# A change to a kernel

A Trainium2 kernel in raw Bass. Each change is traced through the code before it is run; then its result is given, and at the end why.

## The inputs

From the reference program:

~~~python
kernel_name = 'mk_xattn_ffn_d1_seqx_r4_45d182'
~~~

The reference program's inputs, by name, type and shape:

~~~text
x: float32 [32, 128, 256]
ctx_2048: float32 [32, 128, 512]
mask_BxS2_fk1: float32 [32, 128]
L0_xattn_W_src: float32 [512, 512]
L0_xattn_b_src: float32 [512]
L0_xattn_W_tgt: float32 [256, 256]
L0_xattn_b_tgt: float32 [256]
L0_xattn_W_out: float32 [256, 512]
L0_xattn_b_out: float32 [256]
L0_ffn_w1_w: float32 [1024, 256]
L0_ffn_w1_s: float32 [1024]
L0_ffn_w2_w: float32 [1024, 256]
L0_ffn_w2_s: float32 [1024]
L0_ffn_h1_w: float32 [1024, 1024]
L0_ffn_h1_s: float32 [1024]
L0_ffn_h2_w: float32 [1024, 1024]
L0_ffn_h2_s: float32 [1024]
L0_ffn_w3_w: float32 [256, 1024]
L0_ffn_w3_s: float32 [256]
~~~

## The kernel

This version passes the check below. Parts that the changes do not touch are left out, as marked.

~~~python
import numpy as np
import concourse.bass as bass
from concourse import mybir
from contextlib import ExitStack
F32, F32R, I32 = mybir.dt.float32, mybir.dt.float32r, mybir.dt.int32
U16, BF16 = mybir.dt.uint16, mybir.dt.bfloat16
ALU, ACT, AX = mybir.AluOpType, mybir.ActivationFunctionType, mybir.AxisListType
P = 128
B, D, DC, HID = 32, 256, 512, 1024
HEADS, DH = 8, 32
NB = 2
T = NB * P
TILES = B // NB
KD, KC, KH = D // P, DC // P, HID // P
ROWS = P // DH
SCALE = 1.0 / float(np.sqrt(DH))
EPS = 1e-5
CH = 1024
CHUNKS = 2 * KD + 2 * KH + KH * D // CH
EARLY = 2 * KD
WARM = 8
PAD = 8
MASKED = -3.0e38
PER = dict(
# ... lines 25 to 28 left out
    scores_done=1, masked=2, max_ready=2, negmax_ready=2, exp_ready=2, recip=2, probs_ready=2,
    pb_ready=2, p_written=16, p_loaded=64, av_done=2, upd_ready=2,
    o_done=2, x1_ready=2, stats2=4, veps2=2, rstd2=2, xn2_ready=2, x2t_done=2, x2hi_ready=2, x2_ready=2,
    gate_done=4, up_done=4, sil_ready=8, g_ready=8, mid_done=8, gelu_ready=16,
    hi_ready=12, h_ready=12, out_done=2, scaled=1, y_ready=2, stored=16,
)
def program(nc, x, ctxT, mask_row, mask_col, wsT, wvT, wtT, woT, first_rows, second_rows, x_mask_1, w1T, w2T, h1T, h2T,
            w3T, out):
    st = ExitStack()
    with st:
        def sb(name, shape, dt=F32):
            return st.enter_context(nc.sbuf_tensor(name, shape, dt))
        def with_raw(name, k, m):
            at_byte = -(-nc.sbuf_base // 32) * 32
            rounded = sb(name, [P, k, m], F32R)
            return rounded, nc.alloc_sbuf_tensor_at(name + "_raw", [P, k, m], F32, offset=at_byte)
        W1, W1_raw = with_raw("W1", KD, HID)
        W2, W2_raw = with_raw("W2", KD, HID)
# ... lines 47 to 49 left out
        WK, WV = sb("WK", [P, KC, D]), sb("WV", [P, KC, D])
        WQ, WO = sb("WQ", [P, KD, D]), sb("WO", [P, 2 * KD, D])
        NC = 2 * KD + NB + 4 * KH
        firsts = sb("firsts", [P, NC + T + D])
        bcols, mcol_0, scols = firsts[:, 0:2 * KD], firsts[:, 2 * KD:2 * KD + NB], firsts[:, 2 * KD + NB:NC]
        mrow, bv_bc = firsts[:, NC:NC + T], firsts[:, NC + T:]
        seconds = sb("seconds", [P, 2 * D])
        bo_bc, s3_bc = seconds[:, 0:D], seconds[:, D:]
        ident = sb("ident", [P, P])
        neg_half = sb("neg_half", [P, NB])
        act_set = sb("act_set", [P, 1])
        low_bits, low_most, most = sb("low_bits", [P, CHUNKS]), sb("low_most", [P, 2]), sb("most", [1, 2])
        at_byte = -(-nc.sbuf_base // 32) * 32
        look_out = sb("look_out", [P, 2, CH], BF16)
        xt2 = nc.alloc_sbuf_tensor_at("xt2", [P, ROWS, KD, NB, DH], F32, offset=at_byte)
        x2T = nc.alloc_sbuf_tensor_at("x2T", [P, ROWS, KD, NB, DH], F32, offset=at_byte + CH * 2)
        flag = sb("flag", [1, 2], I32)
        x_in, xb, cT = sb("x_in", [P, NB, D]), sb("xb", [P, NB, D]), sb("cT", [P, KC, T])
        mcol, mbias = sb("mcol", [P, NB]), sb("mbias", [P, T])
        st1, mv1 = sb("st1", [P, NB, 6]), sb("mv1", [P, NB, 2])
        ve1, rs1 = sb("ve1", [P, NB]), sb("rs1", [P, NB])
        st2, mv2 = sb("st2", [P, NB, 6]), sb("mv2", [P, NB, 2])
        ve2, rs2 = sb("ve2", [P, NB]), sb("rs2", [P, NB])
        xn, xnT, xnO = sb("xn", [P, NB, D]), sb("xnT", [P, KD, T]), sb("xnO", [P, KD, T])
        kT, qT = sb("kT", [P, KD, T]), sb("qT", [P, KD, T])
        vb, v = sb("vb", [P, NB, D]), sb("v", [P, NB, D])
        pr = [sb(f"pr{j}", [P, ROWS, KD, P]) for j in range(NB)]
        mx, nmx, den, rden = (sb(n, [P, NB, HEADS]) for n in ("mx", "nmx", "den", "rden"))
        pb = [sb(f"pb{j}", [P, ROWS, HEADS * DH]) for j in range(NB)]
        upd = sb("upd", [P, NB, KD, P])
        p_dram = [nc.dram_tensor(f"p_dram{j}", (ROWS, P, HEADS * DH), F32, kind="Internal").ap() for j in range(NB)]
        pT = [pr[j][:].rearrange("p r c s -> p (r c s)").rearrange("p (t h b) -> p t h b", t=ROWS, h=HEADS)
              for j in range(NB)]
        x_dram = nc.dram_tensor("x_dram", (ROWS, P, KD * NB * DH), F32, kind="Internal").ap()
        x2_dram = nc.dram_tensor("x2_dram", (ROWS, P, KD * NB * DH), F32, kind="Internal").ap()
        def turned(buf):
            return buf[:].rearrange("p c t -> p (c t)").rearrange("p (a c j i) -> p a c j i", a=ROWS, c=KD, j=NB)
        x1, res, xn2 = sb("x1", [P, NB, D]), sb("res", [P, NB, D]), sb("xn2", [P, NB, D])
        sb("pad", [P, PAD])
        x2h, x2l = sb("x2h", [P, KD, T], F32R), sb("x2l", [P, KD, T], F32R)
        hAh, hAl = sb("hAh", [P, KH, T], F32R), sb("hAl", [P, KH, T], F32R)
        hBh, tile1_home = with_raw("hBh", KH, T)
        hBl = sb("hBl", [P, KH, T], F32R)
        g, sil = sb("g", [P, 2, 2, T]), sb("sil", [P, 4, T])
        y = sb("y", [P, NB, D])
        xt = sb("xt", [P, ROWS, KD, NB, DH])
        cT_1 = tile1_home[:, 0:KC, :]
        x_in_1 = tile1_home[:, KC:KC + NB * D // T, :]
        mrow_1 = tile1_home[:, KC + NB * D // T, :]
        def cT_of(a):
            return cT_1 if isinstance(a, int) and a == 1 else cT[:]
        def x_of(a):
            return x_in_1 if isinstance(a, int) and a == 1 else x_in[:]
        def mrow_of(a):
            return mrow_1 if isinstance(a, int) and a == 1 else mrow
        F = [st.enter_context(nc.psum_tensor(f"F{i}", [P, 2, T], F32)) for i in range(2)]
        G = [st.enter_context(nc.psum_tensor(f"G{i}", [P, 2 * T], F32)) for i in range(2)]
        S = st.enter_context(nc.psum_tensor("S", [P, ROWS, NB, KD, P], F32))
        def s_bank(r):
            return S[:, r].rearrange("p j c s -> p (j c s)")
        def f_bank(i):
            return F[i][:].rearrange("p h t -> p (h t)")
        p_banks = [[s_bank(0), s_bank(1)], [f_bank(0), s_bank(1)]]
        tail_banks = [s_bank(2), s_bank(3)]
        o_banks = [G[0][:], s_bank(0)]
        def xt_bank(a):
            return f_bank(0) if isinstance(a, int) and a == 1 else G[0][:]
        def q_bank(a):
            return s_bank(1) if isinstance(a, int) and a == 1 else G[0][:]
        def k_part(a, c):
            return s_bank(c)[:, 0:T] if isinstance(a, int) and a == 0 else G[1][:, c * T:(c + 1) * T]
        def q_part(a, c):
            return f_bank(1)[:, 0:T] if isinstance(a, int) and a == 0 and c == 1 else q_bank(a)[:, c * T:(c + 1) * T]
        def v_bank(a):
            return f_bank(a) if isinstance(a, int) and a < 2 else G[1][:]
        def gate_banks(q):
            if q % 2:
                return F[0][:], F[1][:]
            return G[0][:].rearrange("p (h t) -> p h t", h=2), G[1][:].rearrange("p (h t) -> p h t", h=2)
        def mid_bank(f, q):
            if q in (6, 10) and isinstance(f, int) and (f == TILES - 1 or f in (0, TILES - 2) and q == 6):
                return G[0][:].rearrange("p (h t) -> p h t", h=2)
            if q == 8 and isinstance(f, int) and f == 0:
                return G[0][:].rearrange("p (h t) -> p h t", h=2)
            return F[q % 2][:]
        def o_bank(a, j):
            if isinstance(a, int) and a == 1:
                return F[0][:, 0, :] if j else G[1][:, 0:D]
            return G[1][:, j * D:(j + 1) * D]
        def sem(name):
            return st.enter_context(nc.semaphore(name))
        x_loaded = sem("x_loaded")
        x_loaded_1 = sem("x_loaded_1")
        ctx_loaded = sem("ctx_loaded")
        ctx_loaded_1 = sem("ctx_loaded_1")
        mrow_loaded = sem("mrow_loaded")
        mcol_loaded = sem("mcol_loaded")
        xn_ready = sem("xn_ready")
        xt_ready = sem("xt_ready")
        x_written = sem("x_written")
        xT_loaded = sem("xT_loaded")
        xt2_ready = sem("xt2_ready")
        x2_written = sem("x2_written")
        x2T_loaded = sem("x2T_loaded")
        mask_bias_ready = sem("mask_bias_ready")
        stats1 = sem("stats1")
        veps1 = sem("veps1")
        rstd1 = sem("rstd1")
        xb_ready = sem("xb_ready")
        res_ready = sem("res_ready")
        xt_done = sem("xt_done")
        k_done = sem("k_done")
        q_done = sem("q_done")
        v_done = sem("v_done")
        xnT_ready = sem("xnT_ready")
        xnO_ready = sem("xnO_ready")
        kT_ready = sem("kT_ready")
        qT_ready = sem("qT_ready")
        vb_ready = sem("vb_ready")
        v_ready = sem("v_ready")
        scores_done = sem("scores_done")
        masked = sem("masked")
        max_ready = sem("max_ready")
        negmax_ready = sem("negmax_ready")
        exp_ready = sem("exp_ready")
        recip = sem("recip")
        probs_ready = sem("probs_ready")
        q_first_done = sem("q_first_done")
        first_masked = sem("first_masked")
        first_max = sem("first_max")
        first_negmax = sem("first_negmax")
        first_exp = sem("first_exp")
        first_recip = sem("first_recip")
        first_probs = sem("first_probs")
        pt_done = sem("pt_done")
        ptA_ready = sem("ptA_ready")
        ptV_ready = sem("ptV_ready")
        pb_ready = sem("pb_ready")
        p_written = [sem(f"p_written{j}") for j in range(NB)]
        p_loaded = [sem(f"p_loaded{j}") for j in range(NB)]
        av_done = sem("av_done")
        upd_ready = sem("upd_ready")
        o_done = sem("o_done")
        x1_ready = sem("x1_ready")
        stats2 = sem("stats2")
        veps2 = sem("veps2")
        rstd2 = sem("rstd2")
        xn2_ready = sem("xn2_ready")
        x2t_done = sem("x2t_done")
        x2hi_ready = sem("x2hi_ready")
        x2_ready = sem("x2_ready")
        gate_done = sem("gate_done")
        up_done = sem("up_done")
        sil_ready = sem("sil_ready")
        g_ready = sem("g_ready")
        mid_done = sem("mid_done")
        gelu_ready = sem("gelu_ready")
        hi_ready = sem("hi_ready")
        h_ready = sem("h_ready")
        out_done = sem("out_done")
        y_ready = sem("y_ready")
        scaled = [sem(f"scaled{j}") for j in range(2)]
        stored = [sem(f"stored{j}") for j in range(2)]
        consts_ready = sem("consts_ready")
        cleared = sem("cleared")
        act_set_ready = sem("act_set_ready")
        k_step_loaded = [sem(f"k_step_loaded{k}") for k in range(KC)]
        wq_loaded = sem("wq_loaded")
        wv_loaded = sem("wv_loaded")
        wo_loaded = sem("wo_loaded")
        firsts_loaded = sem("firsts_loaded")
        seconds_loaded = sem("seconds_loaded")
        chunk_loaded = [sem(f"chunk_loaded{n}") for n in range(CHUNKS)]
        chunk_cast = sem("chunk_cast")
        raw_loaded = sem("raw_loaded")
# ... lines 225 to 231 left out
        def at(name, tile, k):
            value = tile * PER[name] + k
            return max(value, 0) if isinstance(value, int) else value
        big = ((w1T, W1_raw, W1), (w2T, W2_raw, W2), (h1T, H1_raw, H1), (h2T, H2_raw, H2), (w3T, W3_raw, W3))
        chunks = [(src[:, k:k + CH // W.shape[2], :], raw[:, k:k + CH // W.shape[2], :], W[:, k:k + CH // W.shape[2], :])
# ... lines 237 to 240 left out
        def wait_x(engine, a):
            if isinstance(a, int) and a == 1:
                engine.wait_ge(x_loaded_1, 16)
            else:
                engine.wait_ge(x_loaded, 16 if isinstance(a, int) and a == 0 else at("x_loaded", a - 1, 16))
        def wait_ctx(engine, a):
            if isinstance(a, int) and a == 0:
                for k in range(KC):
                    engine.wait_ge(k_step_loaded[k], 32)
            elif isinstance(a, int) and a == 1:
                engine.wait_ge(ctx_loaded_1, 16)
            else:
                engine.wait_ge(ctx_loaded, at("ctx_loaded", a - 2, 16))
        def wait_mrow(engine, a):
            if isinstance(a, int) and a == 0:
                engine.wait_ge(firsts_loaded, 16)
            elif isinstance(a, int) and a == 1:
                engine.wait_ge(x_loaded_1, 16)
            else:
                engine.wait_ge(mrow_loaded, at("mrow_loaded", a - 2, 16))
        def low_halves(n):
            return chunks[n][1].bitcast(U16).rearrange("p k (m two) -> p (k m) two", two=2)[:, :, 0]
        block = st.enter_context(nc.Block())
        @block.sync
        def _(sp):
            def load_ctx(m):
                sp.wait_ge(v_done, at("v_done", m - 1, 1))
                sp.dma_start(cT[:], ctxT[bass.ds(m, 1)].rearrange("o p n -> (o p) n")).then_inc(ctx_loaded, 16)
            def load_mask_row(m):
                last = 0 if isinstance(m, int) and m == 2 else m - 1
                sp.wait_ge(kT_ready, at("kT_ready", last, 2))
                sp.wait_ge(qT_ready, at("qT_ready", last, 2))
                sp.wait_ge(mask_bias_ready, at("mask_bias_ready", last, 1))
                sp.dma_start(mrow, mask_row[bass.ds(m, 1)].broadcast_to([P, T])).then_inc(mrow_loaded, 16)
            def load_mask_col(m):
                sp.wait_ge(v_ready, at("v_ready", m - 1, 2))
                sp.dma_start(mcol[:], mask_col[bass.ds(m, 1)].rearrange("o p n -> (o p) n")).then_inc(mcol_loaded, 16)
            def load_x(m):
                last = 0 if isinstance(m, int) and m == 2 else m - 1
                sp.wait_ge(xn_ready, at("xn_ready", last, 2))
                sp.wait_ge(xb_ready, at("xb_ready", last, 2))
                sp.dma_start(x_in[:], x[bass.ds(m, 1)].rearrange("o p n -> (o p) n")).then_inc(x_loaded, 16)
            def write_p(a, j):
                sp.wait_ge(pb_ready, at("pb_ready", a - 1, j + 1))
                sp.dma_start(p_dram[j].rearrange("s p n -> p s n"), pb[j][:]).then_inc(p_written[j], 16)
            def read_p(a, j):
                sp.wait_ge(p_written[j], at("p_written", a - 1, 16))
                for s in range(ROWS):
                    sp.dma_start(pr[j][s * DH:(s + 1) * DH].rearrange("p r c s -> p (r c s)").rearrange("p (t n) -> p t n", t=ROWS),
                                 p_dram[j][s].rearrange("(t a) n -> a t n", a=DH)).then_inc(p_loaded[j], 16)
            def turn_x(m):
                sp.wait_ge(xt_ready, at("xt_ready", m - 3, 2))
# ... lines 293 to 298 left out
                for q in range(ROWS):
                    sp.dma_start(xnT[q * DH:(q + 1) * DH].rearrange("p c t -> p (c t)").rearrange("p (a n) -> p a n", a=ROWS),
                                 x_dram[q].rearrange("(a b) n -> b a n", b=DH)).then_inc(xT_loaded, 16)
            def turn_x2(a):
                sp.wait_ge(xt2_ready, at("xt2_ready", a - 1, 2))
# ... lines 304 to 308 left out
                for q in range(ROWS):
                    sp.dma_start(x2T[q * DH:(q + 1) * DH].rearrange("p a c j i -> p a (c j i)"),
                                 x2_dram[q].rearrange("(a b) n -> b a n", b=DH)).then_inc(x2T_loaded, 16)
            def store(f):
                for j in range(NB):
                    sp.wait_ge(y_ready, at("y_ready", f, j + 1))
                    sp.dma_start(out[bass.ds(f * NB + j, 1)].rearrange("o p n -> (o p) n"),
                                 y[:, j, :]).then_inc(stored[j], 16)
# ... lines 317 to 333 left out
            def load_chunks(ns):
                for n in ns:
                    src, raw, _ = chunks[n]
                    sp.dma_start(raw, src).then_inc(chunk_loaded[n], 16)
# ... lines 338 to 390 left out
        def _(pe):
# ... lines 392 to 403 left out
            def project_k_0(ks):
                for k in ks:
                    pe.wait_ge(k_step_loaded[k], 32)
                    for c in range(KD):
                        ins = mm(k_part(0, c), WK[:, k, c * P:(c + 1) * P], cT[:, k, :], start=k == 0, stop=k == KC - 1)
                        if k == KC - 1:
                            ins.then_inc(k_done, 1)
# ... lines 411 to 420 left out
            def project_q(a, cs=range(KD), ks=range(KD)):
# ... lines 422 to 430 left out
                for c in cs:
                    to = q_part(a, c)
                    for k in ks:
                        if by_dma:
                            ins = mm(to.rearrange("p (j a i) -> p j a i", j=NB, a=ROWS), WQ[:, k, c * P:(c + 1) * P],
                                     turned(xnT)[:, :, k].rearrange("p a j i -> p j a i"), start=k == 0, stop=k == KD - 1)
                        else:
                            ins = mm(to, WQ[:, k, c * P:(c + 1) * P], xnT[:, k, :], start=k == 0, stop=k == KD - 1)
                    if c == 0 and isinstance(a, int) and a == 0:
                        ins.then_inc(q_first_done, 1)
                if cs[-1] == KD - 1 and ks[-1] == KD - 1:
                    ins.then_inc(q_done, 1)
            def project_v(a, js=range(NB)):
                pe.wait_ge(wv_loaded, 16)
                wait_ctx(pe, a)
                if isinstance(a, int) and a == 1:
                    pe.wait_ge(qT_ready, at("qT_ready", 0, 2))
                elif not isinstance(a, int) or a > 1:
                    pe.wait_ge(kT_ready, at("kT_ready", a, 2))
                for j in js:
                    for k in range(KC):
                        ins = mm(v_bank(a)[:, j * D:(j + 1) * D], cT_of(a)[:, k, j * P:(j + 1) * P], WV[:, k, :],
                                 start=k == 0, stop=k == KC - 1)
                if js[-1] == NB - 1:
                    ins.then_inc(v_done, 1)
            def scores(a):
                pe.wait_ge(masked, at("masked", a - 1, 2))
                if isinstance(a, int) and a == 1:
                    pe.wait_ge(x2_ready, at("x2_ready", 0, 2))
                    pe.wait_ge(qT_ready, at("qT_ready", 1, 2))
                for c in range(KD):
                    pe.wait_ge(kT_ready, at("kT_ready", a, c + 1))
                    pe.wait_ge(qT_ready, at("qT_ready", a, c + 1))
                    for j in range(NB):
                        for r in range(ROWS):
                            rows = slice(r * DH, (r + 1) * DH)
                            ins = mm(S[:, r, j, c, :], qT[rows, c, j * P:(j + 1) * P],
                                     kT[rows, c, j * P:(j + 1) * P], start=True, stop=True)
                ins.then_inc(scores_done, 1)
            def transpose_p_0(j, halves):
                for half in halves:
                    if j == 0:
                        pe.wait_ge(probs_ready, at("probs_ready", 0, 1))
                        pe.wait_ge(masked, at("masked", 0, 2))
                    else:
                        pe.wait_ge(v_ready, at("v_ready", 0, 2))
                        pe.wait_ge(ptV_ready, 1)
                        if half == 0:
                            pe.wait_ge(first_probs, 1)
                        else:
                            pe.wait_ge(probs_ready, at("probs_ready", 0, 2))
                    for c in range(KD):
                        for r in (2 * half, 2 * half + 1):
                            ins = nc.tensor.transpose(p_banks[j][c][:, r * P:(r + 1) * P], pr[j][:, r, c, :], ident[:])
                        if half == 1:
                            ins.then_inc(pt_done, 1)
            def attend_0(j):
                pe.wait_ge(v_ready, at("v_ready", 0, 2))
                pe.wait_ge(ptA_ready, j + 1)
                pe.wait_ge(ptV_ready, j + 1)
                for c in range(KD):
                    for r in range(ROWS):
                        h = c * ROWS + r
                        ins = mm(tail_banks[j][r * DH:(r + 1) * DH, c * P:(c + 1) * P], v[:, j, h * DH:(h + 1) * DH],
                                 pr[j][:, r, c, :], start=True, stop=True)
                ins.then_inc(av_done, 1)
            def out_proj_x_0(j):
                pe.wait_ge(xnO_ready, at("xnO_ready", 0, 1))
                pe.wait_ge(wo_loaded, 16)
                if j == 0:
                    pe.wait_ge(qT_ready, at("qT_ready", 0, 2))
                else:
                    pe.wait_ge(ptA_ready, 1)
                for k in range(KD):
                    mm(o_banks[j][:, 0:D], xnO[:, k, j * P:(j + 1) * P], WO[:, k, :], start=k == 0, stop=False)
            def out_proj_u_0(j):
                pe.wait_ge(upd_ready, at("upd_ready", 0, j + 1))
                for k in range(KD):
                    ins = mm(o_banks[j][:, 0:D], upd[:, j, k, :], WO[:, KD + k, :], start=False, stop=k == KD - 1)
                ins.then_inc(o_done, 1)
            def transpose_x2_0(j):
                pe.wait_ge(xn2_ready, at("xn2_ready", 0, j + 1))
                for c in range(KD):
                    ins = nc.tensor.transpose(tail_banks[j][:, c * P:(c + 1) * P], xn2[:, j, c * P:(c + 1) * P], ident[:])
                ins.then_inc(x2t_done, 1)
            def attend(a):
                pe.wait_ge(v_ready, at("v_ready", a, 2))
                if isinstance(a, int) and a in (1, TILES - 1):
                    pe.wait_ge(gelu_ready, at("gelu_ready", a - 1, 6))
                else:
                    pe.wait_ge(qT_ready, at("qT_ready", a + 1, 2))
                for j in range(NB):
                    pe.wait_ge(p_loaded[j], at("p_loaded", a - 1, 64))
                    for c in range(KD):
                        for r in range(ROWS):
                            h = c * ROWS + r
                            to = G[0][r * DH:(r + 1) * DH, (j * KD + c) * P:(j * KD + c + 1) * P]
                            ins = mm(to.rearrange("p (t b) -> p t b", t=ROWS), v[:, j, h * DH:(h + 1) * DH],
                                     pT[j][:, :, r * KD + c, :], start=True, stop=True)
                ins.then_inc(av_done, 2)
            def out_proj(a):
                pe.wait_ge(xnO_ready, at("xnO_ready", a, 1))
                pe.wait_ge(wo_loaded, 16)
                if isinstance(a, int) and a == TILES - 1:
                    pe.wait_ge(g_ready, at("g_ready", a - 1, KH))
                else:
                    pe.wait_ge(vb_ready, at("vb_ready", a + 1, 1))
                for j in range(NB):
                    for k in range(2 * KD):
                        if j == 0 and k == KD:
                            pe.wait_ge(upd_ready, at("upd_ready", a, 2))
                        lhsT = xnO[:, k, j * P:(j + 1) * P] if k < KD else upd[:, j, k - KD, :]
                        ins = mm(G[1][:, j * D:(j + 1) * D], lhsT, WO[:, k, :], start=k == 0, stop=k == 2 * KD - 1)
                ins.then_inc(o_done, 2)
            def out_proj_x(a):
                pe.wait_ge(xnO_ready, at("xnO_ready", a, 1))
                pe.wait_ge(wo_loaded, 16)
                pe.wait_ge(vb_ready, at("vb_ready", a + 1, 1))
                pe.wait_ge(gelu_ready, at("gelu_ready", a - 1, 2))
                for j in range(NB):
                    for k in range(KD):
                        mm(o_bank(a, j), xnO[:, k, j * P:(j + 1) * P], WO[:, k, :], start=k == 0, stop=False)
            def out_proj_u(a):
                pe.wait_ge(upd_ready, at("upd_ready", a, 2))
                for j in range(NB):
                    for k in range(KD):
                        ins = mm(o_bank(a, j), upd[:, j, k, :], WO[:, KD + k, :], start=False, stop=k == KD - 1)
                ins.then_inc(o_done, 2)
            def part_product(bank, W, k, cols, part, first, last, general):
                if general:
                    return mm(bank, W[1][:, k, cols], part[:, k, :].bitcast(F32), start=first, stop=last)
                return mm(bank, W[0][:, k, cols], part[:, k, :], start=first, stop=last)
            def ffn_group(bank, W, cols, hi, lo, general, ready=None):
                kk = W[0].shape[1]
                for k in range(kk):
                    if ready is not None:
                        ready(k)
                    part_product(bank, W, k, cols, hi, k == 0, False, general)
                    ins = part_product(bank, W, k, cols, lo, False, k == kk - 1, general)
                return ins
            def gate_up(f, q, general):
                gate_bank, up_bank = gate_banks(q)
                pe.wait_ge(x2_ready, at("x2_ready", f, 2))
                if q == 1 and isinstance(f, int) and f == 0:
                    pe.wait_ge(xnT_ready, at("xnT_ready", 1, 1))
                elif q == 1:
                    pe.wait_ge(scaled[0], at("scaled", f - 1, 1))
                elif q > 1:
                    pe.wait_ge(sil_ready, at("sil_ready", f, 2 * q - 2))
                for h in range(2):
                    cols = slice((2 * q + h) * P, (2 * q + h + 1) * P)
                    ins = ffn_group(gate_bank[:, h, :], (W1, W1_raw), cols, x2h, x2l, general)
                ins.then_inc(gate_done, 1)
                if q == 0 and isinstance(f, int) and f == 0:
                    pe.wait_ge(kT_ready, at("kT_ready", 1, 2))
                elif q == 1 and isinstance(f, int) and f == 0:
                    pe.wait_ge(vb_ready, at("vb_ready", 1, 1))
                elif q == 1:
                    pe.wait_ge(scaled[1], at("scaled", f - 1, 1))
                elif q > 1:
                    pe.wait_ge(g_ready, at("g_ready", f, 2 * q - 2))
                for h in range(2):
                    cols = slice((2 * q + h) * P, (2 * q + h + 1) * P)
                    ins = ffn_group(up_bank[:, h, :], (W2, W2_raw), cols, x2h, x2l, general)
                ins.then_inc(up_done, 1)
            def middle_bank(f, q):
                if q == 4:
                    pe.wait_ge(sil_ready, at("sil_ready", f, KH))
                elif q == 5:
                    pe.wait_ge(g_ready, at("g_ready", f, KH))
                    if isinstance(f, int) and f == 0:
                        pe.wait_ge(vb_ready, at("vb_ready", 1, 1))
                elif q == 6 and isinstance(f, int) and f == 0:
                    pe.wait_ge(qT_ready, at("qT_ready", 2, 2))
                elif q == 6 and isinstance(f, int) and f >= TILES - 2:
                    pe.wait_ge(sil_ready, at("sil_ready", f, KH - 2))
                elif q == 7 and isinstance(f, int) and (f == 0 or f >= TILES - 2):
                    pe.wait_ge(gelu_ready, at("gelu_ready", f, 4))
                elif q == 8 and isinstance(f, int) and f == 0:
                    pe.wait_ge(upd_ready, at("upd_ready", 1, 2))
                elif q == 8 and isinstance(f, int) and f >= TILES - 2:
                    pe.wait_ge(gelu_ready, at("gelu_ready", f, 2))
                elif q == 10 and isinstance(f, int) and f == 0:
                    pe.wait_ge(gelu_ready, at("gelu_ready", f, 10))
                    pe.wait_ge(x1_ready, at("x1_ready", 1, 2))
                elif q == 10 and isinstance(f, int) and f == TILES - 1:
                    pe.wait_ge(gelu_ready, at("gelu_ready", f, 6))
                else:
                    pe.wait_ge(gelu_ready, at("gelu_ready", f, 2 * (q - 5)))
            def middle_steps(f, q, half, ks, general):
                W, hi, lo = ((H1, H1_raw), hAh, hAl) if q < 8 else ((H2, H2_raw), hBh, hBl)
                m = 2 * (q % 4) + half
                for k in ks:
                    if m == 0 and k % 2 == 0:
                        pe.wait_ge(h_ready, at("h_ready", f, q - 4 + k // 2 + 1))
                    cols = slice(m * P, (m + 1) * P)
                    part_product(mid_bank(f, q)[:, half, :], W, k, cols, hi, k == 0, False, general)
                    ins = part_product(mid_bank(f, q)[:, half, :], W, k, cols, lo, False, k == KH - 1, general)
                if half and ks[-1] == KH - 1:
                    ins.then_inc(mid_done, 1)
            def middle(f, q, half, general):
                if half == 0 and q in (4, 8) and isinstance(f, int) and f == 0:
                    pe.wait_ge(chunk_cast, EARLY + (q // 4) * KH)
                    if q == 8 and general:
                        pe.wait_ge(raw_loaded, 112)
                if half == 0:
                    middle_bank(f, q)
                middle_steps(f, q, half, range(KH), general)
            def middle_three(f, q, general):
                three = (q, q + 1, q + 2)
                for ks in (range(4), (4, 5), (6, 7)):
# ... lines 642 to 647 left out
            def ffn_out(f, general):
# ... lines 649 to 653 left out
                for j, ks in order:
                    if ks[0] == 0:
                        pe.wait_ge(gelu_ready, at("gelu_ready", f, 14 + 2 * j))
                    for k in ks:
                        if j == 0 and k % 2 == 0:
# ... lines 659 to 735 left out
            for _ in range(WARM):
                mm(F[0][:, 0, 0:P], upd[:, 0, 0, :], upd[:, 0, 0, :], start=True, stop=True)
            project_k_0((0, 1))
            pe.wait_ge(consts_ready, 4)
# ... lines 740 to 753 left out
                all_exact = pe.value_load(flag[0:1, 1:2], min_val=0, max_val=1)
                with pe.If(all_exact):
                    tiles(False)
                with pe.Else():
                    pe.wait_ge(raw_loaded, 80)
                    tiles(True)
            with pe.Else():
                pe.wait_ge(raw_loaded, 32)
                gates_part(0, 1, 2, True)
                pe.wait_ge(raw_loaded, 80)
                tiles(True)
        @block.scalar
        def _(act):
            fn = nc.scalar.activation
            def silu(f, q):
                gate_bank, _ = gate_banks(q)
                for p in (2 * q, 2 * q + 1):
                    if not isinstance(f, int):
                        act.wait_ge(g_ready, at("g_ready", f, max(p - 3, 0)))
                    act.wait_ge(gate_done, at("gate_done", f, q + 1))
                    if isinstance(f, int) and (f or p > 3):
                        act.wait_ge(g_ready, at("g_ready", f, max(p - 3, 0)))
                    fn(sil[:, p % 4, :], gate_bank[:, p % 2, :], ACT.Silu, scale=scols[:, p:p + 1]).then_inc(sil_ready, 1)
            def gelu(f, q):
                act.wait_ge(h_ready, at("h_ready", f, q - 1))
                act.wait_ge(mid_done, at("mid_done", f, q - 3))
                for m in (0, 1):
                    col = KH + 2 * q + m
                    fn(g[:, q % 2, m, :], mid_bank(f, q)[:, m, :], ACT.Gelu,
                       scale=scols[:, col:col + 1]).then_inc(gelu_ready, 1)
            def copy_xnT(a):
                act.wait_ge(xt_done, at("xt_done", a, 1))
                act.wait_ge(q_done, at("q_done", a - 1, 1))
                act.wait_ge(xnO_ready, at("xnO_ready", a - 1, 1))
                fn(xnT[:].rearrange("p c t -> p (c t)"), xt_bank(a), ACT.Copy).then_inc(xnT_ready, 1)
            def keep_xnT(a):
                if isinstance(a, int) and a < 3:
                    act.wait_ge(xnT_ready, at("xnT_ready", a, 1))
                else:
                    act.wait_ge(xT_loaded, at("xT_loaded", a - 3, 64))
                act.wait_ge(o_done, at("o_done", a - 1, 2))
                if isinstance(a, int) and a < 3:
                    fn(xnO[:], xnT[:], ACT.Copy).then_inc(xnO_ready, 1)
                else:
                    for k in range(KD):
                        ins = fn(xnO[:, k, :].rearrange("p (j a i) -> p a j i", j=NB, a=ROWS), turned(xnT)[:, :, k], ACT.Copy)
                    ins.then_inc(xnO_ready, 1)
            def exps(a, j):
                act.wait_ge(negmax_ready, at("negmax_ready", a, j + 1))
                for r in range(ROWS):
                    for c in range(KD):
                        h = r * KD + c
                        ins = fn(pr[j][:, r, c, :], pr[j][:, r, c, :], ACT.Exp, bias=nmx[:, j, h:h + 1],
                                 scale=SCALE, accum_out=den[:, j, h:h + 1])
                ins.then_inc(exp_ready, 1)
            def exps_0(j):
                for r in range(ROWS):
                    if r == 0:
                        act.wait_ge(first_negmax, j + 1)
                    elif r == 2:
                        act.wait_ge(negmax_ready, at("negmax_ready", 0, j + 1))
                    for c in range(KD):
                        h = r * KD + c
                        ins = fn(pr[j][:, r, c, :], pr[j][:, r, c, :], ACT.Exp, bias=nmx[:, j, h:h + 1],
                                 scale=SCALE, accum_out=den[:, j, h:h + 1])
                    if r == 1:
                        ins.then_inc(first_exp, 1)
                ins.then_inc(exp_ready, 1)
            def scale_v(a):
                act.wait_ge(vb_ready, at("vb_ready", a, 1))
                act.wait_ge(mcol_loaded, at("mcol_loaded", a - 1, 16))
                act.wait_ge(av_done, at("av_done", a - 1, 2))
                for j in range(NB):
                    fn(v[:, j, :], vb[:, j, :], ACT.Copy, scale=mcol[:, j:j + 1]).then_inc(v_ready, 1)
            def copy_pT_0(j):
                act.wait_ge(pt_done, 2 * j + 1)
                fn(pr[j][:, :, 0, :], p_banks[j][0].rearrange("p (r t) -> p r t", r=ROWS), ACT.Copy).then_inc(ptA_ready, 1)
            def copy_upd_0(j):
                act.wait_ge(av_done, at("av_done", 0, j + 1))
                fn(upd[:, j].rearrange("p c t -> p (c t)"), tail_banks[j][:, 0:KD * P], ACT.Copy).then_inc(upd_ready, 1)
            def x2_hi_0(j):
                act.wait_ge(x2t_done, at("x2t_done", 0, j + 1))
                fn(x2h[:, :, j * P:(j + 1) * P], tail_banks[j][:, 0:KD * P].rearrange("p (c t) -> p c t", c=KD),
                   ACT.Copy).then_inc(x2hi_ready, 1)
            def copy_upd(a):
                act.wait_ge(av_done, at("av_done", a, 2))
                act.wait_ge(o_done, at("o_done", a - 1, 2))
                fn(upd[:].rearrange("p j c t -> p (j c t)"), G[0][:], ACT.Copy).then_inc(upd_ready, 2)
            def x2_hi(a):
                act.wait_ge(x2T_loaded, at("x2T_loaded", a - 1, 64))
                act.wait_ge(up_done, at("up_done", a - 1, 4))
                for k in range(KD):
                    fn(x2h[:, k, :].rearrange("p (j a i) -> p a j i", j=NB, a=ROWS), x2T[:, :, k], ACT.Copy).then_inc(x2hi_ready, 1)
            def look(ns):
                for n in ns:
                    act.wait_ge(chunk_loaded[n], 16)
                    looked = on_act.index(n)
                    act.wait_ge(act_looked, max(looked - 1, 0))
                    fn(look_out[:, looked % 2, :], low_halves(n), ACT.Copy,
                       accum_out=low_bits[:, n:n + 1]).then_inc(act_looked, 1)
            def tile(f, a, n):
                first = isinstance(f, int) and f == 0
                early = isinstance(f, int) and f == TILES - 2
                for q in range(4):
                    silu(f, q)
                    if first:
                        look((on_act[10:12], on_act[12:13], on_act[13:14], on_act[14:15])[q])
                if first:
                    copy_xnT(2)
                    look(on_act[15:])
                if a is not None:
                    if not early:
                        exps(a, 0)
                    if first:
                        scale_v(1)
                    exps(a, 1)
                for q in range(4, 12):
                    gelu(f, q)
                    if a is not None and q == 7:
                        copy_upd(a)
                        if n is not None:
                            scale_v(n)
                        if isinstance(f, int) and f == TILES - 3:
                            exps(n, 0)
                    if n is not None and q == 8:
                        keep_xnT(n)
                    if a is not None and q == 10:
                        x2_hi(a)
            for k in range(KC):
                act.dma_start(WK[:, k, :], wsT[:, k, :]).then_inc(k_step_loaded[k], 16)
            act.wait_ge(consts_ready, 2)
            fn(act_set[:], neg_half[:, 0:1], ACT.Exp).then_inc(act_set_ready, 1)
            copy_xnT(0)
            keep_xnT(0)
            look(on_act[:3])
            exps_0(0)
            exps_0(1)
            look(on_act[3:4])
            copy_pT_0(0)
            look(on_act[4:5])
            copy_upd_0(0)
            copy_pT_0(1)
            look(on_act[5:6])
            copy_upd_0(1)
            copy_xnT(1)
            look(on_act[6:7])
            keep_xnT(1)
            look(on_act[7:8])
            act.wait_ge(firsts_loaded, 16)
            x2_hi_0(0)
            x2_hi_0(1)
            look(on_act[8:10])
            tile(0, 1, 2)
            with act.Fori(1, TILES - 3) as i:
                tile(i, i + 1, i + 2)
            tile(TILES - 3, TILES - 2, TILES - 1)
            tile(TILES - 2, TILES - 1, None)
            tile(TILES - 1, None, None)
        @block.vector
        def _(dve):
            V = nc.vector
            def keep_residual(f):
                dve.wait_ge(x1_ready, at("x1_ready", f, 2))
                dve.wait_ge(y_ready, at("y_ready", f - 1, 2))
                V.tensor_copy(res[:], x1[:]).then_inc(res_ready, 1)
            def ln1_stats(a):
                wait_x(dve, a)
                for j in range(NB):
                    V.bn_stats(st1[:, j, :], x_of(a)[:, j, :]).then_inc(stats1, 1)
                dve.wait_ge(stats1, at("stats1", a, 2))
                dve.sem_inc(stats_seen, 1)
                for j in range(NB):
                    V.bn_aggr(mv1[:, j, :], st1[:, j, :]).then_inc(stats1, 1)
                dve.wait_ge(stats1, at("stats1", a, 4))
                V.tensor_scalar_add(ve1[:], mv1[:, :, 1], EPS).then_inc(veps1, 1)
# ... lines 929 to 937 left out
            def mask_bias(a):
                wait_mrow(dve, a)
                V.tensor_scalar(mbias[:], mrow_of(a), 0.0, MASKED, ALU.is_equal, ALU.mult).then_inc(mask_bias_ready, 1)
            def bias_mask_k(a, cs=range(KD)):
                wait_mrow(dve, a)
                dve.wait_ge(scores_done, at("scores_done", a - 1, 1))
                dve.wait_ge(k_done, at("k_done", a, 2))
                for c in cs:
                    V.scalar_tensor_tensor(kT[:, c, :], k_part(a, c), bcols[:, c:c + 1],
                                           mrow_of(a), ALU.add, ALU.mult).then_inc(kT_ready, 1)
# ... lines 948 to 957 left out
            def bias_v(a):
                dve.wait_ge(v_done, at("v_done", a, 1))
                dve.wait_ge(v_ready, at("v_ready", a - 1, 2))
                dve.wait_ge(firsts_loaded, 16)
                V.tensor_tensor(vb[:], v_bank(a).rearrange("p (j n) -> p j n", j=NB),
                                    bv_bc.unsqueeze(1).broadcast_to([P, NB, D]), ALU.add).then_inc(vb_ready, 1)
            def bias_v_0():
                dve.wait_ge(v_done, at("v_done", 0, 1))
                dve.wait_ge(bv_masked, 1)
                dve.wait_ge(vb_ready, at("vb_ready", 0, 1))
                for j in range(NB):
                    V.scalar_tensor_tensor(v[:, j, :], v_bank(0)[:, j * D:(j + 1) * D], mcol_0[:, j:j + 1], vb[:, j, :],
                                           ALU.mult, ALU.add).then_inc(v_ready, 1)
            def mask_scores(a, j):
                dve.wait_ge(scores_done, at("scores_done", a, 1))
                dve.wait_ge(av_done, at("av_done", a - 1, 2))
                dve.wait_ge(mask_bias_ready, at("mask_bias_ready", a, 1))
                bias = mbias[:, j * P:(j + 1) * P].unsqueeze(1).unsqueeze(1).broadcast_to([P, ROWS, KD, P])
                V.tensor_tensor(pr[j][:], S[:, :, j, :, :], bias, ALU.add).then_inc(masked, 1)
            def row_max(a, j):
                dve.wait_ge(masked, at("masked", a, j + 1))
                V.tensor_reduce(mx[:, j, :], pr[j][:].rearrange("p r c s -> p (r c) s"),
                                AX.X, ALU.max).then_inc(max_ready, 1)
                dve.wait_ge(max_ready, at("max_ready", a, j + 1))
                dve.wait_ge(exp_ready, at("exp_ready", a - 1, j + 1))
                V.tensor_scalar_mul(nmx[:, j, :], mx[:, j, :], -SCALE).then_inc(negmax_ready, 1)
            def normalise(a, j):
                dve.wait_ge(exp_ready, at("exp_ready", a, j + 1))
                V.reciprocal(rden[:, j, :], den[:, j, :]).then_inc(recip, 1)
                dve.wait_ge(recip, at("recip", a, j + 1))
                p8 = pr[j][:].rearrange("p r c s -> p (r c) s")
                V.tensor_tensor(p8, p8, rden[:, j, :].unsqueeze(2).broadcast_to([P, HEADS, P]),
                                ALU.mult).then_inc(probs_ready, 1)
# ... lines 991 to 1028 left out
            def copy_pT_0(j):
                dve.wait_ge(pt_done, 2 * j + 2)
                V.tensor_copy(pr[j][:, :, 1, :], p_banks[j][1].rearrange("p (r t) -> p r t", r=ROWS)).then_inc(ptV_ready, 1)
            def turn_blocks(a, j):
                dve.wait_ge(probs_ready, at("probs_ready", a, j + 1))
                dve.wait_ge(p_written[j], at("p_written", a - 1, 0))
                V.transpose(pb[j][:].rearrange("p s (h b) -> p h s b", b=DH),
                            pr[j][:].rearrange("p r c (s b) -> p (r c) s b", b=DH)).then_inc(pb_ready, 1)
            def residual_ln2_stats_0(j):
                dve.wait_ge(o_done, at("o_done", 0, j + 1))
# ... lines 1039 to 1047 left out
            def ln2_apply_0(j):
                dve.wait_ge(rstd2, at("rstd2", 0, j + 1))
                V.tensor_scalar(xn2[:, j, :], x1[:, j, :], mv2[:, j, 0:1], rs2[:, j:j + 1],
                                ALU.subtract, ALU.mult).then_inc(xn2_ready, 1)
            def x2_lo_0(j):
                dve.wait_ge(x2hi_ready, at("x2hi_ready", 0, j + 1))
                part = slice(j * P, (j + 1) * P)
                V.tensor_tensor(x2l[:, :, part], tail_banks[j][:, 0:KD * P].rearrange("p (c t) -> p c t", c=KD),
                                x2h[:, :, part].bitcast(F32), ALU.subtract).then_inc(x2_ready, 1)
# ... lines 1057 to 1082 left out
            def x2_lo(a):
                dve.wait_ge(x2hi_ready, at("x2hi_ready", a, 2))
                dve.wait_ge(up_done, at("up_done", a - 1, 4))
                for k in range(KD):
                    V.tensor_tensor(x2l[:, k, :].rearrange("p (j a i) -> p a j i", j=NB, a=ROWS), x2T[:, :, k],
                                    x2h[:, k, :].rearrange("p (j a i) -> p a j i", j=NB, a=ROWS).bitcast(F32),
                                    ALU.subtract).then_inc(x2_ready, 1)
            def turn_x(a):
                dve.wait_ge(xn_ready, at("xn_ready", a, 2))
                if not isinstance(a, int) or a > 3:
                    dve.wait_ge(x_written, at("x_written", a - 4, 16))
                for j in range(NB):
                    V.transpose(xt[:, :, :, j, :].rearrange("p q c i -> p c q i"),
                                xn[:, j, :].rearrange("p (c q b) -> p c q b", c=KD, q=ROWS)).then_inc(xt_ready, 1)
            def turn_x2(a):
                dve.wait_ge(xn2_ready, at("xn2_ready", a, 2))
                if not isinstance(a, int) or a > 1:
                    dve.wait_ge(x2_written, at("x2_written", a - 2, 16))
                for j in range(NB):
                    V.transpose(xt2[:, :, :, j, :].rearrange("p q c i -> p c q i"),
                                xn2[:, j, :].rearrange("p (c q b) -> p c q b", c=KD, q=ROWS)).then_inc(xt2_ready, 1)
            def gate_times_up(f, q):
                _, up_bank = gate_banks(q)
                dve.wait_ge(up_done, at("up_done", f, q + 1))
                dve.wait_ge(h_ready, at("h_ready", f, max(q - 1, 0)))
                for p in (2 * q, 2 * q + 1):
                    dve.wait_ge(sil_ready, at("sil_ready", f, p + 1))
                    V.scalar_tensor_tensor(g[:, q % 2, p % 2, :], up_bank[:, p % 2, :], scols[:, KH + p:KH + p + 1],
                                               sil[:, p % 4, :], ALU.mult, ALU.mult).then_inc(g_ready, 1)
            def split(f, q):
# ... lines 1113 to 1117 left out
                elif q < 8:
                    dve.wait_ge(gelu_ready, at("gelu_ready", f, 2 * (q - 4) + 2))
                    dve.wait_ge(mid_done, at("mid_done", f - 1, 8))
                    if q == 4 and isinstance(f, int) and f == 0:
                        dve.wait_ge(xb_ready, at("xb_ready", 1, 2))
                else:
                    dve.wait_ge(gelu_ready, at("gelu_ready", f, 2 * (q - 4) + 2))
                    dve.wait_ge(mid_done, at("mid_done", f, 4))
                V.tensor_copy(hi[:, pair, :], g[:, q % 2, :, :]).then_inc(hi_ready, 1)
# ... lines 1127 to 1129 left out
            def scale_out(f, j):
                dve.wait_ge(out_done, at("out_done", f, j + 1))
                if j == 0 and isinstance(f, int) and f == 0:
                    dve.wait_ge(seconds_loaded, 16)
                dve.wait_ge(stored[j], at("stored", f - 1, 16))
                V.tensor_tensor(y[:, j, :], F[j][:, 0, :], s3_bc, ALU.mult).then_inc(scaled[j], 1)
            def add_residual(f, j):
                dve.wait_ge(scaled[j], at("scaled", f, 1))
                V.tensor_tensor(y[:, j, :], y[:, j, :], res[:, j, :], ALU.add).then_inc(y_ready, 1)
            def count_low_bits(i, last):
                dve.wait_ge(act_looked, sum(n < last for n in on_act))
                dve.wait_ge(pool_looked, sum(n < last for n in on_pool))
                V.tensor_reduce(low_most[:, i:i + 1], low_bits[:, 0:last], AX.X, ALU.max).then_inc(counted, 1)
            def raise_flag(i):
                dve.wait_ge(low_summed, i + 1)
                V.tensor_scalar(flag[:, i:i + 1], most[:, i:i + 1], 0.0, 1.0, ALU.is_equal, ALU.mult).then_inc(flag_ready, 1)
            def tile(f, a, n, m):
# ... lines 1147 to 1223 left out
                add_residual(f, 1)
            V.memset(upd[:, 0, 0, :], 0.0).then_inc(cleared, 1)
            ln1_stats(0)
            ln1_apply(0)
# ... lines 1228 to 1266 left out
            def inverse_std1(a):
                pool.wait_ge(veps1, at("veps1", a, 1))
                Gp.tensor_tensor(rs1[:], ve1[:], neg_half[:], ALU.pow).then_inc(rstd1, 1)
            def add_bias(a):
                wait_x(pool, a)
                pool.wait_ge(x1_ready, at("x1_ready", a - 1, 2))
                pool.wait_ge(seconds_loaded, 16)
                for j in range(NB):
                    Gp.tensor_tensor(xb[:, j, :], x_of(a)[:, j, :], bo_bc, ALU.add).then_inc(xb_ready, 1)
            def inverse_std2(a):
                pool.wait_ge(veps2, at("veps2", a, 2))
                Gp.tensor_tensor(rs2[:], ve2[:], neg_half[:], ALU.pow).then_inc(rstd2, 2)
            def inverse_std2_0(j):
                pool.wait_ge(veps2, at("veps2", 0, j + 1))
                Gp.tensor_tensor(rs2[:, j:j + 1], ve2[:, j:j + 1], neg_half[:, 0:1], ALU.pow).then_inc(rstd2, 1)
            def sum_low_bits(i):
                pool.wait_ge(counted, i + 1)
                Gp.tensor_reduce(most[:, i:i + 1], low_most[:, i:i + 1], AX.C, ALU.max).then_inc(low_summed, 1)
            def mask_bv():
                pool.wait_ge(firsts_loaded, 16)
                Gp.tensor_scalar(vb[:, 0, :], bv_bc, mcol_0[:, 0:1], None, ALU.mult).then_inc(bv_masked, 1)
                Gp.tensor_scalar(vb[:, 1, :], bv_bc, mcol_0[:, 1:2], None, ALU.mult).then_inc(vb_ready, 1)
            def look(n):
                pool.wait_ge(chunk_loaded[n], 16)
                Gp.tensor_reduce(low_bits[0:1, n:n + 1], low_halves(n), AX.XYZWC, ALU.max).then_inc(pool_looked, 1)
            def cast(n):
                _, raw, W = chunks[n]
                for ns, looked in ((on_act, act_looked), (on_pool, pool_looked)):
                    if n in ns:
                        pool.wait_ge(looked, ns.index(n) + 1)
                Gp.tensor_copy(W, raw).then_inc(chunk_cast, 1)
            def tile(a, n, m):
                inverse_std2(a)
                if n is not None:
                    add_bias(n)
                if m is not None:
                    inverse_std1(m)
# ... lines 1304 to 1350 left out
def kernel(x, ctx_2048, mask_BxS2_fk1, L0_xattn_W_src, L0_xattn_b_src, L0_xattn_W_tgt, L0_xattn_b_tgt,
# ... lines 1352 to 1355 left out
    A = np.asarray
    def by_chunk(w):
        w = A(w).T
        return w.reshape(w.shape[0] // P, P, w.shape[1]).transpose(1, 0, 2)
    def columns(*vs):
        return np.concatenate([A(v).reshape(-1, P).T for v in vs], axis=1)
    def rows(v):
        return np.broadcast_to(A(v).reshape(1, -1), (P, A(v).size))
    Ws, bs = A(L0_xattn_W_src), A(L0_xattn_b_src)
    m = A(mask_BxS2_fk1)
# ... lines 1366 to 1380 left out
    ins = [nc.dram_tensor(n, a.shape, mybir.dt.from_np(a.dtype), kind="ExternalInput").ap() for n, a in arrays.items()]
    out = nc.dram_tensor("out", (B, P, D), F32, kind="ExternalOutput").ap()
    program(nc, *ins, out)
    r = run_bass_kernel_spmd(nc, [arrays], core_ids=[0])
    return r.results[0]["out"]
~~~

## The check

Each version is built for the chip and then run in the instruction-level simulator with its race detector on. The run must end, and the outputs must be finite and agree with the reference within bounds. A version can fail by a data race, a semaphore race, a deadlock, NaN or inf, wrong values, a read of memory that it has not written, or a refusal by the build. The simulator fills memory that was never written with NaN and refuses most reads of bytes that still belong to an earlier tile.

## Change 1, to the kernel above

~~~diff
--- before.py
+++ after.py
@@ -136,6 +136,10 @@
             if isinstance(a, int) and a == 1:
                 return F[0][:, 0, :] if j else G[1][:, 0:D]
             return G[1][:, j * D:(j + 1) * D]
+        def av_bank(a, j):
+            if isinstance(a, int) and a == 1 and j == 1:
+                return f_bank(1)[:, 0:KD * P]
+            return G[0][:, j * KD * P:(j + 1) * KD * P]
         def sem(name):
             return st.enter_context(nc.semaphore(name))
         x_loaded = sem("x_loaded")
@@ -521,13 +525,15 @@
                     pe.wait_ge(qT_ready, at("qT_ready", a + 1, 2))
                 for j in range(NB):
                     pe.wait_ge(p_loaded[j], at("p_loaded", a - 1, 64))
+                    if isinstance(a, int) and a == 1 and j == 1:
+                        pe.wait_ge(gelu_ready, at("gelu_ready", 0, 8))
                     for c in range(KD):
                         for r in range(ROWS):
                             h = c * ROWS + r
-                            to = G[0][r * DH:(r + 1) * DH, (j * KD + c) * P:(j * KD + c + 1) * P]
+                            to = av_bank(a, j)[r * DH:(r + 1) * DH, c * P:(c + 1) * P]
                             ins = mm(to.rearrange("p (t b) -> p t b", t=ROWS), v[:, j, h * DH:(h + 1) * DH],
                                      pT[j][:, :, r * KD + c, :], start=True, stop=True)
-                ins.then_inc(av_done, 2)
+                    ins.then_inc(av_done, 1)
             def out_proj(a):
                 pe.wait_ge(xnO_ready, at("xnO_ready", a, 1))
                 pe.wait_ge(wo_loaded, 16)
@@ -551,8 +557,8 @@
                     for k in range(KD):
                         mm(o_bank(a, j), xnO[:, k, j * P:(j + 1) * P], WO[:, k, :], start=k == 0, stop=False)
             def out_proj_u(a):
-                pe.wait_ge(upd_ready, at("upd_ready", a, 2))
-                for j in range(NB):
+                for j in range(NB):
+                    pe.wait_ge(upd_ready, at("upd_ready", a, j + 1))
                     for k in range(KD):
                         ins = mm(o_bank(a, j), upd[:, j, k, :], WO[:, KD + k, :], start=False, stop=k == KD - 1)
                 ins.then_inc(o_done, 2)
@@ -836,9 +842,14 @@
                 fn(x2h[:, :, j * P:(j + 1) * P], tail_banks[j][:, 0:KD * P].rearrange("p (c t) -> p c t", c=KD),
                    ACT.Copy).then_inc(x2hi_ready, 1)
             def copy_upd(a):
-                act.wait_ge(av_done, at("av_done", a, 2))
                 act.wait_ge(o_done, at("o_done", a - 1, 2))
-                fn(upd[:].rearrange("p j c t -> p (j c t)"), G[0][:], ACT.Copy).then_inc(upd_ready, 2)
+                if isinstance(a, int) and a == 1:
+                    for j in range(NB):
+                        act.wait_ge(av_done, at("av_done", a, j + 1))
+                        fn(upd[:, j].rearrange("p c t -> p (c t)"), av_bank(a, j), ACT.Copy).then_inc(upd_ready, 1)
+                else:
+                    act.wait_ge(av_done, at("av_done", a, 2))
+                    fn(upd[:].rearrange("p j c t -> p (j c t)"), G[0][:], ACT.Copy).then_inc(upd_ready, 2)
             def x2_hi(a):
                 act.wait_ge(x2T_loaded, at("x2T_loaded", a - 1, 64))
                 act.wait_ge(up_done, at("up_done", a - 1, 4))
~~~

### Trace

1. Hunks in order.
 - New `av_bank(a, j)`: `f_bank(1)[:, 0:256]` for integer a=1, j=1; otherwise `G[0][:, j*256:(j+1)*256]`.
 - `attend`: adds a wait on `gelu_ready` for a=1, j=1; its output goes through `av_bank`; `av_done` becomes +1 per j instead of +2 at the end.
 - `out_proj_u`: one `upd_ready` wait per j.
 - `copy_upd`: for a=1, two copies with a wait on `av_done` and +1 on `upd_ready` each; otherwise the old single copy.

2. Shapes. T=256, KD=2, P=128, so `F[1]` is [128, 2, 256] fp32, which is 2 KiB and one bank. `f_bank(1)[:, 0:256]` is the first half of that bank, and `[r*32:(r+1)*32, c*128:(c+1)*128]` stays inside it. For any other a, `j*KD*P + c*P` equals the old `(j*KD+c)*P`. The rearrange "p (t b)" with t=4 gives b=32 as before. A loop value fails `isinstance(a, int)` and takes G[0]. In `copy_upd`, `upd[:, j].rearrange("p c t -> p (c t)")` is [128, 256], matching the bank slice. ScalarE may read PSUM and write SBUF. The operands are legal.

3. Accumulation flags in F[1]. Each product has start and stop both True, so no partial sum is open across c, and the Trainium skill's point about a second `first_mm` clearing another group's bits costs nothing: each group is one matmul. The open groups at that time are those of `out_proj_x(1)`, in `o_bank(1,0)`=G[1] and `o_bank(1,1)`=F[0]. Neither is F[1] or G[0].

4. Count of `av_done`, PER 2. Tile 0 gives +1 from each `attend_0(j)`: 2. `attend(1)` now brings it to 3 after j=0 and 4 after j=1. `copy_upd(1)` waits 2+1=3, then 4. In a middle tile a=7: 14 before, 15, 16; `copy_upd(7)` waits 16. The last, a=15: 30, 31, 32, with a wait on 32. `scale_v` and `mask_scores` wait on at(a-1, 2), still the full count. Does 3 imply all of j=0? The skill states that matmuls start and complete in program order, so the increment on the last j=0 product covers the earlier ones.

5. Count of `upd_ready`. Tile 0 leaves 2. For a=1, ScalarE adds 1 twice: 3, 4. `out_proj_u(1)` waits 3 before reading `upd[:, 0]`, 4 before `upd[:, 1]`. For a=7 the single copy jumps from 14 to 16; the wait on 16 is met by that one increment, after the whole of `upd` is written. `out_proj` keeps its wait on the full count. `middle_bank` at q=8, f=0 waits at(1,2)=4, so both copies. Every threshold names a unique increment on one engine.

6. `upd` overwrite. `act.wait_ge(o_done, at("o_done", a - 1, 2))` now comes first and covers both copies. For a=1 that is `o_done` 2, both of tile 0's `out_proj_u_0`. The old pair of waits merely changed order; `o_done` of tile 0 does not depend on `av_done` of tile 1.

7. Who used F[1] before `attend(1)` j=1? For f=0, `mid_bank` gives q=4 F[0], q=5 F[1], q=6 G[0], q=7 F[1], q=8 G[0], q=9 F[1], q=10 F[0], q=11 F[1]. `gelu` adds 2 per q starting at q=4, so 8 means q=4 to 7 have all been read out. Earlier F[1] users, `q_part(0, 1)`, `v_bank(1)` and the odd-q gates and ups, are behind q=5: `middle_bank` at q=5 waits `g_ready` 8 and `vb_ready` of tile 1. With 8 reached, the gelu reads of q=7 in F[1] are finished, so no collision with ScalarE remains. For j=0, G[0] is still covered by `gelu_ready` 6, which includes q=6.

8. Who uses F[1] afterwards? The next writer is q=9. `middle_bank` for q=9 waits only `gelu_ready` 8, which says nothing of the new copy. Can q=9 overwrite the attention output before ScalarE has read it? q=8 on the same PE queue waits `upd_ready` 4, and that is reached only by the second copy, reading F[1]. If q=8 is entered before q=9, as the counts of `gelu_ready` and `mid_done` demand, the wait holds q=9 too. For the same reason q=8's write to G[0] follows the j=0 copy. `project_q(2)` uses G[0] and precedes q=6 through the wait on `qT_ready` of tile 2; `k_part(2)` and `v_bank(2)` are G[1].

9. New concurrency: ScalarE reads G[0] for j=0 while PE writes F[1] for j=1. Different tensors of one bank each. `out_proj_u(1)` j=0 writes G[1] while ScalarE reads F[1]: also different banks. The skill's collision rule is met.

10. Can the wait on `gelu_ready` 8 deadlock? It needs `gelu(0,7)`, which waits `mid_done` 4 and `h_ready` 6. In `act` `tile`, gelu 7 comes before `copy_upd(1)`, so ScalarE does not need `av_done` 4 to reach it. `h_ready` 6 needs split work fed by gelu 4 and 5. VectorE work behind `o_done` of tile 1 already needed `copy_upd(1)`, after gelu 7, so it could not have stood before these splits. What remains is PE order: if `attend(1)` were queued before q=7's last products, PE would block on its own later work. The PE `tiles` and `middle_part` are left out, so this is not visible. The printed lines agree with q=7 first: `copy_upd` follows gelu 7, and `middle_bank` at q=7 has no wait on any attention copy. The old wait on gelu 6 protects G[0] in either order and settles nothing.

11. The j=0 part does not depend on the new wait, and `p_loaded[1]` comes from DMA work behind `exps(1,1)`, which ScalarE issues before gelu 4. No cycle there.

12. Weighing. Counts, shapes and banks close. The riskiest new access is the j=1 product into F[1], between q=7 and q=9; it is closed by `gelu_ready` 8 in front and by q=8's `pe.wait_ge(upd_ready, at("upd_ready", 1, 2))` behind. The residual risk is a hang if the unseen PE order puts `attend(1)` before the end of q=7. The forecast is that this version will pass.

Verdict before the run: it passes the check (chance of passing: 76 in 100).

### Result

The version passed the check.

## Why change 1 passed

A near version failed with a data race:

~~~text
PsumBankConflict: PSUM bank conflict (core 0): Activation READ(G0) and the earlier PE WRITE(G0) both use PSUM bank 2, partitions 0-31, and nothing orders them: the earlier instruction is PE instruction #381 and engine Activation is only synchronized with PE instructions through #376.
Prior Instruction I-879 :  PE Matmult out=[dt.float32@G0_set+384:[[512, 32], [1, 128]]] in=[dt.float32@pr1_set+32:[[1024, 128], [256, 4], [1, 32]], dt.float32@v_set+384:[[512, 128], [1, 32]]] start_tensor_calc=True stop_tensor_calc=True tile_size=(128, 32) tile_position=(0, 0) 
[cut]
~~~

From that version to this one:

~~~diff
--- before.py
+++ after.py
@@ -137,4 +137,8 @@
                 return F[0][:, 0, :] if j else G[1][:, 0:D]
             return G[1][:, j * D:(j + 1) * D]
+        def av_bank(a, j):
+            if isinstance(a, int) and a == 1 and j == 1:
+                return f_bank(1)[:, 0:KD * P]
+            return G[0][:, j * KD * P:(j + 1) * KD * P]
         def sem(name):
             return st.enter_context(nc.semaphore(name))
@@ -522,8 +526,10 @@
                 for j in range(NB):
                     pe.wait_ge(p_loaded[j], at("p_loaded", a - 1, 64))
+                    if isinstance(a, int) and a == 1 and j == 1:
+                        pe.wait_ge(gelu_ready, at("gelu_ready", 0, 8))
                     for c in range(KD):
                         for r in range(ROWS):
                             h = c * ROWS + r
-                            to = G[0][r * DH:(r + 1) * DH, (j * KD + c) * P:(j * KD + c + 1) * P]
+                            to = av_bank(a, j)[r * DH:(r + 1) * DH, c * P:(c + 1) * P]
                             ins = mm(to.rearrange("p (t b) -> p t b", t=ROWS), v[:, j, h * DH:(h + 1) * DH],
                                      pT[j][:, :, r * KD + c, :], start=True, stop=True)
@@ -841,6 +847,5 @@
                     for j in range(NB):
                         act.wait_ge(av_done, at("av_done", a, j + 1))
-                        fn(upd[:, j].rearrange("p c t -> p (c t)"), G[0][:, j * KD * P:(j + 1) * KD * P],
-                           ACT.Copy).then_inc(upd_ready, 1)
+                        fn(upd[:, j].rearrange("p c t -> p (c t)"), av_bank(a, j), ACT.Copy).then_inc(upd_ready, 1)
                 else:
                     act.wait_ge(av_done, at("av_done", a, 2))
~~~

The easiest place to break is the overlap the change creates: ScalarE copies the j=0 attention output while TensorE is still writing j=1. The near version made that overlap with both halves in `G[0]`. Its copy of j=0 waited only for the first of tile 1's two `av_done` increments.

The message names PE instruction #381 writing `G0_set+384`. Since 384 = 256 + 128, that is j=1, c=1, and partitions 0-31 make it r=0. ScalarE was synchronized with PE only through #376, likely the last j=0 product.

The halves hold different columns, but the message gives the rule by bank and partitions. The Trainium skill's PSUM page says the same: two engines on one bank and 32-partition quadrant collide even at disjoint columns.

`return f_bank(1)[:, 0:KD * P]` moves j=1 to another bank, and `copy_upd` reads through the same `av_bank`. In front, `pe.wait_ge(gelu_ready, at("gelu_ready", 0, 8))` lets the q=7 reads of `F[1]` finish. Behind, q=8 waits `at("upd_ready", 1, 2)`, which is 4, before q=9 reuses `F[1]`.

The earlier kernel was protected by `act.wait_ge(av_done, at("av_done", a, 2))`: no copy began until all products were done.

On a chip. No chip run of this version is shown, and a pass in the simulator leaves that open.

The trace in hindsight. The forecast was right. Step 9 decided it: the j=0 read in `G[0]` and the j=1 write in `F[1]` use different banks. Steps 7 and 8 guard `F[1]` before and after.

Step 7 has one false phrase: it lists "the odd-q gates and ups" as users of F[1]. `return F[0][:], F[1][:]` puts odd-q gates in `F[0]`; only the ups are in `F[1]`. Its conclusion stands.

Step 10 rested on left-out lines, the PE order in `tiles` and `middle_part`; the pass settles that `attend(1)` does not block q=7 in the simulator. Step 8 assumed that q=8 is entered before q=9; the pass reported no race there.

To carry over. When a wait for a whole PSUM result is split so that one engine drains the first part while TensorE writes the second, check that the parts lie in different banks or in different 32-partition quadrants, and check the new bank's previous readers and next writer.
